# A change to a kernel

A Trainium2 kernel in Tile. Each change is traced through the code before it is run; then its result is given, and at the end why.

## The inputs

The reference program's inputs, by name, type and shape:

~~~text
x: float32 [8, 2048, 128]
adj: int32 [2048, 2048]
L0_gnn_W: float32 [128, 128]
L0_gnn_a: float32 [256, 1]
L0_gnn_node_weights: float32 [2048]
L0_gnn_node_bias: float32 [2048]
L0_gnn_ln_gamma: float32 [128]
L0_gnn_ln_beta: float32 [128]
L1_gnn_W_q: float32 [128, 128]
L1_gnn_W_k: float32 [128, 128]
L1_gnn_W_v: float32 [128, 128]
L1_gnn_W_o: float32 [128, 128]
L1_gnn_b_o: float32 [128]
L2_gnn_W_self: float32 [128, 128]
L2_gnn_b_self: float32 [128]
L2_gnn_W_neigh: float32 [128, 128]
L2_gnn_b_neigh: float32 [128]
L3_gnn_W: float32 [128, 128]
L3_gnn_a: float32 [256, 1]
~~~

## The kernel

This version passes the check below. Parts that the changes do not touch are left out, as marked.

~~~python
import math
from contextlib import ExitStack
import concourse.bass as bass
import concourse.tile as tile
from concourse import mybir
from concourse.masks import make_identity
from concourse._compat import with_exitstack
F32 = mybir.dt.float32
BF16 = mybir.dt.bfloat16
FP8 = mybir.dt.float8e4
I8 = mybir.dt.int8
I32 = mybir.dt.int32
AF = mybir.ActivationFunctionType
ALU = mybir.AluOpType
AX = mybir.AxisListType
P = 128
# ... lines 17 to 19 left out
HIGHEST = 3.0e38
UP = float(2.0**80)
# ... lines 22 to 47 left out
):
    nc = tc.nc
    B, N, F = x.shape
    T = N // P
    G = T // 4
# ... lines 53 to 55 left out
    const = pool("const", 1)
# ... lines 57 to 59 left out
    ep = pool("ep", 4)
    tp = pool("tp", 2)
    op = pool("op", 1)
    mp = pool("mp", 4)
    mg = pool("mg", 2)
    mtp = pool("mtp", 3)
    bp = pool("bp", 1)
    h0p = pool("h0p", 1)
    sp2 = pool("sp2", 1)
    hp3 = pool("hp3", 4)
# ... lines 70 to 80 left out
    count = [0]
    def new(pool_, tag, s, shape, dt=F32):
        count[0] += 1
        return pool_.tile(list(shape), dt, tag=tag, name=f"{s}_{count[0]}")
    def small(s, shape, dt=F32):
        return new(sl if s.startswith("ln_") else sm, s, s, shape, dt)
    unread = []
    held = [0]
    def psum(s, shape=(P, 4, P), dt=F32, n=1):
        while held[0] + len(unread) + n > 3:
            unread.pop(0)[0]()
        ts = [new(ps2, "ps2", s, shape, dt) for _ in range(n)]
        return ts[0] if n == 1 else ts
    def later(f):
        unread.append([f])
        return unread[-1]
    def settle(item=None):
        for u in [u for u in unread if item is None or u is item]:
# ... lines 99 to 111 left out
    def load_x(b):
        ts = []
        for g in range(G):
            t = new(xp, "x", "x", (P, 4, F))
            nc.sync.dma_start(out=t, in_=x_chunk(b, g))
            ts.append(t)
        xs[b].extend(ts)
    ident = const.tile([P, P], F32, name="ident")
    make_identity(nc, ident)
    ident_bf = const.tile([P, P], BF16, name="ident_bf")
    nc.vector.tensor_copy(ident_bf, ident)
    stack = const.tile([P, HD], F32, name="stack")
    nc.vector.tensor_reduce(
        stack, ident.rearrange("p (g d) -> p d g", g=4), AX.X, ALU.add
    )
    neg_half = const.tile([P, T], F32, name="neg_half")
    nc.gpsimd.memset(neg_half, -0.5)
    def load_w(name, ap):
        t = const.tile([P, P], F32, name=name)
        nc.scalar.dma_start(out=t, in_=ap)
        return t
    def load_row(name, ap):
# ... lines 134 to 140 stand in the diff
    wo = load_w("wo", W_o)
# ... lines 142 to 159 stand in the diff
    nc.vector.tensor_copy(cols, pcol)
    nw1 = const.tile([P, T], F32, name="nw1")
    nc.vector.tensor_scalar(nw1, cols[:, 0:T], 1.0, None, ALU.add)
    nb = cols[:, T : 2 * T]
# ... lines 164 to 176 stand in the diff
    mg_all = [
        dr.tile([P, T, n * P], FP8, tag=f"mg{k}", name=f"mg_all{k}")
        for k, (_, n) in enumerate(GROUPS)
    ]
    dv_all = dr.tile([T, P], F32, tag="dv", name="dv_all")
    hb_all = [dr.tile([P, 4, P], F32, tag=f"hb{g}", name=f"hb_all{g}") for g in range(G)]
# ... lines 183 to 192 stand in the diff
                self.add(weight * max(len(fns) / len(stages), 0.5), *fns)
        @property
        def weight(self):
            return sum(w for w, _ in self)
    def run(steps):
        for _, fns in steps:
            settle()
            for f in fns:
                f()
        settle()
    def merged(a, b, share=1.0):
        out = Steps()
        wa, wb = a.weight, b.weight
        done = 0.0
        k = 0
        for w, fns in a:
            out.add(w, *fns)
            done += w
            gone = sum(v for v, _ in b[:k])
            while k < len(b) and gone / wb < done / wa / share:
                out.add(*((b[k][0],) + tuple(b[k][1])))
                gone += b[k][0]
                k += 1
        for w, fns in b[k:]:
            out.add(w, *fns)
        return out
    def norm_stages(src, dst, relu=False):
        st = {}
        def stats(g):
            s = small("ln_s", (P, 4, 6))
            mv = small("ln_mv", (P, 4, 2))
            t = src(g)
            for k in range(4):
                nc.vector.bn_stats(s[:, k, :], t[:, k, :])
            for k in range(4):
                nc.vector.bn_aggr(mv[:, k, :], s[:, k, :])
            ve = small("ln_ve", (P, 4))
            nc.vector.tensor_scalar(ve, mv[:, :, 1], EPS, None, ALU.add)
            st[g] = (mv, ve)
        def root(g):
            mv, ve = st[g]
            r = small("ln_r", (P, 4))
            nc.gpsimd.tensor_tensor(r, ve, neg_half[:, 0:4], ALU.pow)
            st[g] = (mv, r)
        def apply(g):
            mv, r = st.pop(g)
            t, d = src(g), dst(g)
            for k in range(4):
                nc.vector.tensor_scalar(
                    d[:, k, :], t[:, k, :], mv[:, k, 0:1], r[:, k : k + 1],
                    ALU.subtract, ALU.mult,
                )
        def shift(g):
            mv, r = st[g]
            m = small("ln_m", (P, 4))
            nc.vector.scalar_tensor_tensor(m, mv[:, :, 0], -1.0, r, ALU.mult, ALU.mult)
            st[g] = (m, r)
        def apply_relu(g):
            m, r = st.pop(g)
            t, d = src(g), dst(g)
            for k in range(4):
                nc.scalar.activation(
                    d[:, k, :], t[:, k, :], AF.Relu, bias=m[:, k : k + 1], scale=r[:, k : k + 1]
                )
        return [stats, root, shift, apply_relu] if relu else [stats, root, apply]
    def turn(src, dst, func=AF.Copy, to=None):
        pt = psum("ptr")
        for k in range(4):
            nc.tensor.transpose(pt[:, k, :], src[:, k, 0:P], ident)
        def read():
            nc.scalar.activation(dst, flat(pt), func)
            if to is not None:
                nc.sync.dma_start(out=to, in_=dst)
        later(read)
    def rows_times(srcT, w, name):
        pt = psum(name)
        for k in range(4):
            nc.tensor.matmul(pt[:, k, :], srcT[:, k * P : (k + 1) * P], w, start=True, stop=True)
        return pt
    def along_free(col, dst):
        n = col.shape[1]
        pt = psum("prow", (n, P))
        nc.tensor.transpose(pt, col, ident)
        def read():
            row = small("row", (T, P))[0:n, :]
            nc.vector.tensor_copy(row, pt)
            d = new(dr2, "rowd", "rowd", (T, P))
            nc.sync.dma_start(out=d[0:n, :], in_=row)
            nc.sync.dma_start(
                out=dst, in_=d[0:n, :].rearrange("t p -> (t p)").partition_broadcast(P)
            )
        later(read)
    def gat_scores(st, g, hT, a12):
        if g == 0:
            st["s1"] = small("s1", (P, T))
            st["s2"] = small("s2", (P, T))
            st["s2a"] = small("s2a", (P, T))
            st["s2n"] = small("s2n", (P, T))
        c = slice(4 * g, 4 * g + 4)
        pc = psum("psc", (P, 4, 2))
        for k in range(4):
            nc.tensor.matmul(pc[:, k, :], hT[:, k * P : (k + 1) * P], a12, start=True, stop=True)
        def read():
            nc.vector.tensor_copy(st["s1"][:, c], pc[:, :, 0])
            nc.vector.tensor_copy(st["s2"][:, c], pc[:, :, 1])
            nc.vector.tensor_scalar(st["s2a"][:, c], st["s2"][:, c], ALPHA, None, ALU.mult)
            nc.vector.tensor_scalar(st["s2n"][:, c], st["s2"][:, c], -1.0 / UP, None, ALU.mult)
        later(read)
# ... lines 301 to 311 stand in the diff
        )
    def gat_loop(st, finish, maxima):
        steps = Steps()
        gr = {}
        def fetch(k):
            i0, n = GROUPS[k]
            gr[k] = {"mt": [], "e": {}}
        def fetch_mask(k, half):
            i0, n = GROUPS[k]
            t = new(mtp, "mt", "mg", (P, 8, n * P), FP8)
            nc.sync.dma_start(out=t, in_=mg_all[k][:, half * 8 : half * 8 + 8, :])
            gr[k]["mt"].append(t)
        def maximum(k, q):
            i0, n = GROUPS[k]
            if maxima and q < n:
                gat_maximum(st, i0 + q)
        def shifts(k):
            i0, n = GROUPS[k]
            s1 = st["s1"][:, i0 : i0 + n]
            u = small("gu", (P, 3))[:, 0:n]
            nc.vector.tensor_tensor(u, s1, st["mn"][:, i0 : i0 + n], ALU.subtract)
            m = small("gm", (P, 3))[:, 0:n]
            nc.vector.scalar_tensor_tensor(m, u, ALPHA, u, ALU.mult, ALU.max)
            cab = small("cab", (P, 6))[:, 0 : 2 * n]
            nc.vector.tensor_tensor(cab[:, 0:n], s1, m, ALU.subtract)
            nc.vector.scalar_tensor_tensor(
                cab[:, n : 2 * n], s1, ALPHA, m, ALU.mult, ALU.subtract
            )
            gr[k]["cab"] = cab
        def spread(k):
            n = GROUPS[k][1]
            t = new(abp, "ab", "ab", (P, 2 * n * P))
            along_free(gr[k]["cab"], t)
            gr[k]["a"], gr[k]["b"] = t[:, 0 : n * P], t[:, n * P : 2 * n * P]
        def ahead(k):
            if k >= len(GROUPS):
# ... lines 348 to 396 left out
        def ended(k, jp):
            if jp != T // 2 - 1:
                return
            i0, n = GROUPS[k]
# ... lines 401 to 408 left out
        for fns in ahead(0):
            steps.add(2.0, *fns)
        items = []
        for k in range(len(GROUPS)):
            items += [(k, jp) for jp in range(T // 2)] + [None]
        stages = [low, high, exps, masked, product, ended, closed]
        nxt = []
        for step in range(len(items) + len(stages) - 1):
            fns = []
            if step < len(items) and items[step]:
                k, jp = items[step]
                if jp == 0:
                    nxt = ahead(k + 1)
                if 0 < jp <= len(nxt):
                    fns += nxt[jp - 1]
            for s in reversed(range(len(stages))):
                if 0 <= step - s < len(items) and items[step - s]:
                    fns.append(lambda f=stages[s], a=items[step - s]: f(*a))
            steps.add(2.6, *fns)
        return steps
    def layer0_ahead(b):
        st, h, hT, h2T = {}, {}, {}, {}
        def load(g):
            h[g] = new(hp3, "h", "h", (P, 4, P))
            nc.sync.dma_start(out=h[g], in_=x_chunk(b, g))
        def weigh(g):
            for k in range(4):
                t = 4 * g + k
                nc.gpsimd.tensor_scalar(
                    h[g][:, k, :], h[g][:, k, :], nw1[:, t : t + 1], nb[:, t : t + 1],
                    ALU.mult, ALU.add,
                )
        def turned(g):
            hT[g] = chunk("h0T")
            turn(h.pop(g), hT[g])
        def project(g):
            if g == 0:
                st["haug"] = new(h0p, "h0", "haug", (P, T, P + 1))
                nc.gpsimd.memset(st["haug"][:, :, P : P + 1], 1.0)
            pt = rows_times(hT.pop(g), w0, "ph")
            later(lambda: nc.scalar.copy(st["haug"][:, 4 * g : 4 * g + 4, 0:P], pt))
        def hv(g):
            return st["haug"][:, 4 * g : 4 * g + 4, 0:P]
        def scale(g):
            nc.gpsimd.tensor_tensor(hv(g), hv(g), bc_mid(gam, 4), ALU.mult)
        def shift(g):
            nc.gpsimd.tensor_tensor(hv(g), hv(g), bc_mid(bet, 4), ALU.add)
        def turned2(g):
            h2T[g] = chunk("h0nT")
# ... lines 458 to 464 stand in the diff
            + norm_stages(hv, hv)
            + [scale, shift, turned2, lambda g: gat_scores(st, g, h2T.pop(g), a12_0)],
            1.0,
        )
        return st, steps
    def layer0_maxima(st):
        steps = Steps()
        st["mn"] = None
        for it in range(T):
            steps.add(1.0, lambda it=it: gat_maximum(st, it))
        return steps
    def layer0_loop(b, st, maxima=False):
        xb = xs[b]
        def finish(i0, n, acc, rec):
            hq = new(hpp, "hp", "hp", (P, 3, P))
            ex = new(hpp, "ex", "ex", (P, 3, P))
            for q in range(n):
                nc.vector.scalar_tensor_tensor(
                    hq[:, q, :], acc[:, q, 0:P], rec[:, q : q + 1], st["haug"][:, i0 + q, 0:P],
                    ALU.mult, ALU.add,
                )
            nc.scalar.activation(ex[:, 0:n, :], hq[:, 0:n, :], AF.Exp)
            def add():
                for q in range(n):
                    xg = xb[(i0 + q) // 4][:, (i0 + q) % 4, :]
                    nc.vector.scalar_tensor_tensor(xg, ex[:, q, :], 1.0, xg, ALU.min, ALU.add)
# ... lines 491 to 497 stand in the diff
        qd = [new(dr2, f"qd{g}", "qd", (P, 512)) for g in range(G)]
        kd = [new(dr2, f"kd{g}", "kd", (P, 512)) for g in range(G)]
        vd = [new(dr2, f"vd{g}", "vd", (NH, P, 4, HD)) for g in range(G)]
        attn[b] = (qd, kd, vd)
        ready[b] = 0
        def hdst(g):
            if g not in h:
                h[g] = new(hp3, "h", "h", (P, 4, P))
            return h[g]
        def turned(g):
            hT[g] = chunk("h1T")
            turn(h.pop(g), hT[g], AF.Relu)
            nc.gpsimd.tensor_tensor(xb[g], xb[g], bc_mid(bo1, 4), ALU.add)
        def project(g):
            pq = psum("pq", (P, 512))
            nc.tensor.matmul(pq, wq, hT[g], start=True, stop=True)
            def read_q():
                qs = chunk("qs")
                nc.scalar.activation(qs, pq, AF.Copy, scale=-1.0 / (math.sqrt(HD) * UP))
                nc.sync.dma_start(out=qd[g], in_=qs)
            later(read_q)
            pk = psum("pk", (P, 512))
            nc.tensor.matmul(pk, wk, hT[g], start=True, stop=True)
            def read_k():
                kc = chunk("kc")
                nc.scalar.copy(kc, pk)
                nc.sync.dma_start(out=kd[g], in_=kc)
            later(read_k)
        def project_v(g):
            pv = rows_times(hT.pop(g), wv, "pv")
            def read_v():
                vc = chunk("vc")
                nc.scalar.copy(
                    vc.rearrange("p (h k d) -> p h k d", h=NH, k=4),
                    pv.rearrange("p k (h d) -> p h k d", h=NH),
                )
                nc.sync.dma_start(
                    out=vd[g].rearrange("h p k d -> p h (k d)"),
                    in_=vc.rearrange("p (h c) -> p h c", h=NH),
# ... lines 537 to 549 stand in the diff
        hd = [new(dr2, f"hd{g}", "hd", (P, 512)) for g in range(G)]
        def hdst(g):
            if g not in h:
                h[g] = new(hp3, "h", "h", (P, 4, P))
            return h[g]
        def part0(g):
            if g == 0:
                st["hm"] = new(bp, "big", "hm", (P, T, 3, P), BF16)
# ... lines 558 to 560 left out
        def rest0(g):
            nc.vector.scalar_tensor_tensor(
                h[g], h[g], 0.0, st["hm"][:, 4 * g : 4 * g + 4, 0, :], ALU.max, ALU.subtract
            )
        def part1(g):
            nc.scalar.copy(st["hm"][:, 4 * g : 4 * g + 4, 1, :], h[g])
        def rest1(g):
            nc.vector.tensor_tensor(
                st["hm"][:, 4 * g : 4 * g + 4, 2, :], h[g],
# ... lines 570 to 581 stand in the diff
            st["mt", g, half] = t
        def gather(g, q):
            if q == 0:
                st["pa"] = new(psg, "g", "pagg", (P, 512))
            for j in range(2 * q, 2 * q + 2):
                for s in range(3):
# ... lines 588 to 595 left out
        def mean(g):
            dv = chunk("dv")
            nc.sync.dma_start(
                out=dv,
                in_=dv_all[4 * g : 4 * g + 4, :].rearrange("t p -> (t p)").partition_broadcast(P),
            )
            st["hT"] = chunk("h2T")
            nc.sync.dma_start(out=st["hT"], in_=hd[g])
            st["ag"] = chunk("agT")
            nc.vector.tensor_tensor(st["ag"], st["pa"], dv, ALU.mult)
        def combine(g):
            pt = psum("pn")
            for k in range(4):
                c = slice(k * P, (k + 1) * P)
                nc.tensor.matmul(pt[:, k, :], st["hT"][:, c], wself, start=True, stop=False)
                nc.tensor.matmul(pt[:, k, :], st["ag"][:, c], wneigh, start=False, stop=True)
            hb = chunk("hb")
            nc.sync.dma_start(out=hb, in_=flat(hb_all[g]))
            def read():
                y = chunk("y")
                nc.vector.tensor_tensor(y, flat(pt), hb, ALU.add)
                xg = flat(xb[g])
                nc.vector.scalar_tensor_tensor(xg, y, 0.0, xg, ALU.max, ALU.add)
            later(read)
        agg = Steps()
        agg.add(0.3, lambda: fetch(0, 0))
        for g in range(G):
            for q in range(8):
                fns = []
                if q == 1:
                    fns.append(lambda g=g: fetch(g, 1))
                if q == 4 and g + 1 < G:
                    fns.append(lambda g=g: fetch(g + 1, 0))
                if q == 2 and g:
                    fns.append(lambda g=g: combine(g - 1))
                fns.append(lambda g=g, q=q: gather(g, q))
# ... lines 632 to 639 stand in the diff
            if g not in h:
                h[g] = new(hp3, "h", "h", (P, 4, P))
            return h[g]
        def turned(g):
            hT[g] = chunk("h3T")
            turn(h.pop(g), hT[g], AF.Relu)
        def project(g):
            if g == 0:
                st["haug"] = new(bp, "big", "haug", (P, T, P + 1))
# ... lines 649 to 662 stand in the diff
                xg = xb[it // 4][:, it % 4, :]
                nc.vector.scalar_tensor_tensor(
                    xg, acc[:, q, 0:P], rec[:, q : q + 1], xg, ALU.mult, ALU.add
                )
                if it % 4 == 3:
                    g = it // 4
                    nc.sync.dma_start(
                        out=out[b, g * 512 : (g + 1) * 512, :].rearrange("(t p) f -> p t f", p=P),
# ... lines 671 to 677 stand in the diff
        assert ready[b] == G
        qd, kd, vd = attn[b]
        r = slice(hh * HD, (hh + 1) * HD)
        k = new(kp, "ks", "ks", (P, 512))
        v = new(kp, "vv", "vv", (P, T, HD))
        for g in range(G):
# ... lines 684 to 686 left out
    def queries(b, ib, hh):
        t = new(qp, "qr", "qr", (P, 256))
        src = attn[b][0][ib // 2][hh * HD : (hh + 1) * HD, (ib % 2) * 256 : (ib % 2) * 256 + 256]
# ... lines 690 to 692 left out
    def mask_rows(b, it):
        t = new(mp, "pm", "pm", (P, N), I8)
        nc.sync.dma_start(out=t, in_=pm_all[it])
        masks[b, it] = t
    def scores(blk, t):
        b, hh = blk["b"], blk["hh"]
        blk["sc"] = psum("sc", (P, 1024), n=2)
        held[0] += 2
        for g in range(4):
            r = slice(g * HD, (g + 1) * HD)
# ... lines 703 to 709 left out
    def masked_scores(blk, t):
        b = blk["b"]
        e = new(ep, "e", "e", (P, N))
        pm = masks[b, 2 * blk["ib"] + t]
        mh = small("amh", (P, 2))
# ... lines 715 to 720 left out
        nc.vector.tensor_tensor(blk["mn"][:, t : t + 1], mh[:, 0:1], mh[:, 1:2], ALU.min)
        blk["e"].append(e)
    def exponentials(blk, t):
        nc.scalar.activation(
            blk["e"][t], blk["e"][t], AF.Exp, scale=-1.0, bias=blk["mn"][:, t : t + 1],
            accum_out=blk["ao"]["sum"][:, t, blk["hh"] : blk["hh"] + 1],
        )
    def turned(blk, w):
        pt = psum("pt", (P, 4, 2, P))
# ... lines 730 to 735 left out
    def copied(blk, w):
        eT = new(tp, "eT", "eT", (P, 4, 256))
# ... lines 738 to 754 left out
    def finished(blk):
        pair, ib, b, ao = blk["pair"], blk["ib"], blk["b"], blk["ao"]
        p = blk["hh"] // 2
        def copy():
            ao[p] = new(op, f"oT{p}", "oT", (P, 512))
            nc.scalar.copy(ao[p], flat(pair["acc"]))
            if p == 1:
                ao["rec"] = new(op, "rec", "rec", (P, 2, P))
                inv = small("ainv", (P, 2, NH))
                nc.vector.reciprocal(inv, ao["sum"])
                nc.vector.tensor_copy(
                    ao["rec"].rearrange("p t (h d) -> p t h d", h=NH),
                    inv.unsqueeze(3).to_broadcast([P, 2, NH, HD]),
                )
        def gather():
            ao["ps"] = psum("po", (P, 2, 256))
            for h in range(NH):
                nc.tensor.matmul(
                    ao["ps"][h * HD : (h + 1) * HD, 0, :],
                    stack,
                    ao[h // 2][:, (h % 2) * 256 : (h % 2) * 256 + 256],
# ... lines 776 to 778 left out
            for t in range(2):
                nc.tensor.transpose(
                    ao["ps"][:, 1, t * P : (t + 1) * P],
                    ao["rec"][:, t, :],
                    ident,
                )
            ao["weigh"] = later(weighed)
        def inverses():
            if "rT" not in ao:
                ao["rT"] = new(op, "rT", "rT", (P, 256))
                nc.scalar.copy(ao["rT"], ao["ps"][:, 1, :])
        def weighed():
            inverses()
            ao["T"] = new(op, "aoT", "aoT", (P, 256))
            nc.vector.tensor_tensor(ao["T"], ao["ps"][:, 0, :], ao["rT"], ALU.mult)
        def back():
            pw = psum("pwo", (P, 2, P))
            for t in range(2):
                nc.tensor.matmul(
                    pw[:, t, :], ao["T"][:, t * P : (t + 1) * P], wo, start=True, stop=True
# ... lines 799 to 805 stand in the diff
            return [wait, copy]
        return [
            wait, copy, wait, gather, inverses, lambda: settle(ao["weigh"]), wait, back, wait,
            lambda: settle(ao["last"]),
        ]
    blocks = [(b, ib, hh) for b in range(B) for ib in range(N // 256) for hh in range(NH)]
    SUB = 12
    state = {"exp": None, "old": None, "older": None, "ahead": None, "pair": None, "ao": None}
    def block_steps(n):
        blk = {"e": [], "eT": {}}
        def begin():
            if n < len(blocks):
                b, ib, hh = blocks[n]
                blk.update(b=b, ib=ib, hh=hh)
                if n == 0:
                    for t in range(2):
                        mask_rows(0, t)
                    heads(0, 0)
                    state["ahead"] = queries(b, ib, hh)
                blk["q"] = state["ahead"]
                blk["mn"] = small("amn", (P, 2))
                if hh % 2 == 0:
                    state["pair"] = {}
                blk["pair"] = state["pair"]
                if hh == 0:
                    state["ao"] = {"sum": small("asum", (P, 2, NH))}
                blk["ao"] = state["ao"]
            else:
                blk["none"] = True
            state["new"] = blk
        def prefetch():
            if n + 1 < len(blocks):
                b, ib, hh = blocks[n + 1]
                if (b, hh) not in ks_t:
                    heads(b, hh)
                state["ahead"] = queries(b, ib, hh)
                if hh in (2, 3) and (ib < N // 256 - 1 or b + 1 < B):
                    b2, i2 = (b, ib + 1) if ib < N // 256 - 1 else (b + 1, 0)
                    mask_rows(b2, 2 * i2 + hh - 2)
        def real(k):
            return state[k] is not None and "none" not in state[k]
        def sub(t, s):
            def go():
                if t == 0 and s == 0:
                    begin()
# ... lines 851 to 864 left out
                if s in (3, 4) and real("old"):
                    turned(old, 2 * t + s - 3)
                if s in (4, 5) and real("old"):
                    copied(old, 2 * t + s - 4)
                if s == 2 and t == 0:
                    prefetch()
                    if real("older") and older["hh"] % 2 == 1:
                        pending.extend(finished(older))
                if pending:
                    pending.pop(0)()
                if t == 1 and s == 5:
                    state["older"], state["old"] = old, blk
# ... lines 877 to 938 stand in the diff
                lo, hi = max(i0, 4 * g), min(i0 + n, 4 * g + 4)
                if lo < hi:
                    nc.sync.dma_start(
                        out=mt_all[g][:, :, (lo - 4 * g) * P : (hi - 4 * g) * P],
                        in_=mg_all[k][:, :, (lo - i0) * P : (hi - i0) * P],
                    )
    ENGINES = {
        mybir.EngineType.PE,
        mybir.EngineType.DVE,
        mybir.EngineType.Activation,
        mybir.EngineType.Pool,
# ... lines 950 to 964 stand in the diff
        per = SUB * NH * (N // 256)
        LAG = 2 * SUB + 14
        pos = [0]
        def work(side, end):
            first = pos[0]
            side = [
                (w / len(fns), f, k == 0) for w, fns in side for k, f in enumerate(fns)
            ]
            total, done, k = sum(w for w, _, _ in side), 0.0, 0
            def one(w, f, first):
                if first:
                    settle()
                f()
                return w
            while pos[0] < end:
                mains[pos[0]]()
                pos[0] += 1
                want = total * (pos[0] - first) / (end - first)
                while k < len(side) and done <= want:
                    done += one(*side[k])
                    k += 1
            for item in side[k:]:
                one(*item)
            settle()
        sts = {}
        for b in range(B):
# ... lines 991 to 997 stand in the diff
                sts[1], pre = layer0_ahead(1)
                side.extend(pre)
                side.add(0.0, regroup)
            if b + 1 < B:
                xs[b + 1] = []
                side.insert(0 if b else len(side), (0.0, [lambda b=b: gat_rows(sts[b + 1])]))
                top = layer0_maxima(sts[b + 1])
                side.extend(merged(agg, top) if agg else top)
# ... lines 1006 to 1012 stand in the diff
                if loop3:
                    side.extend(merged(loop3, tail, 0.7))
                else:
# ... lines 1016 to 1035 stand in the diff
    "L0_gnn_W",
    "L0_gnn_a",
    "L0_gnn_node_weights",
    "L0_gnn_node_bias",
    "L0_gnn_ln_gamma",
    "L0_gnn_ln_beta",
    "L1_gnn_W_q",
# ... lines 1043 to 1054 left out
def kernel(**inputs):
# ... lines 1056 to 1062 left out
    for name in _INS:
        a = _np.ascontiguousarray(inputs[name])
        arrays[f"in_{name}_dram"] = a
        args.append(
            nc.dram_tensor(
# ... lines 1068 to 1070 left out
    for i, (shape, dtype) in enumerate(_OUTS):
        dt = _mybir.dt.from_np(_np.dtype(dtype))
        args.append(nc.dram_tensor(f"out_{i}_dram", shape, dt, kind="ExternalOutput").ap())
# ... lines 1074 to 1078 left out
~~~

## The check

Each version is built for the chip and then run in the instruction-level simulator with its race detector on. The run must end, and the outputs must be finite and agree with the reference within bounds. A version can fail by a data race, a semaphore race, a deadlock, NaN or inf, wrong values, a read of memory that it has not written, or a refusal by the build. The simulator fills memory that was never written with NaN and refuses most reads of bytes that still belong to an earlier tile. Tile gives a tile its slot at its first write; tiles of one tag take their slots in the order in which the code first writes them, while other ready work may be reordered; a deadlock over slots is found when the kernel is built.

## Change 1, to the kernel above

~~~diff
--- before.py
+++ after.py
@@ -134,7 +134,15 @@
         t = const.tile([P, P], F32, name=name)
         nc.scalar.dma_start(out=t, in_=ap.partition_broadcast(P))
         return t
+    NR = 2 * T + 4
+    rows = const.tile([NR, P], F32, name="rows")
+    nc.scalar.dma_start(out=rows[0:T], in_=node_w.rearrange("(t p) -> t p", p=P))
+    nc.scalar.dma_start(out=rows[T : 2 * T], in_=node_b.rearrange("(t p) -> t p", p=P))
+    nc.scalar.dma_start(out=rows[2 * T : 2 * T + 2], in_=a0.rearrange("(c f) o -> c (f o)", c=2))
+    nc.scalar.dma_start(out=rows[2 * T + 2 : NR], in_=a3.rearrange("(c f) o -> c (f o)", c=2))
     w0 = load_w("w0", W0)
+    gam = load_row("gam", ln_g)
+    bet = load_row("bet", ln_b)
     wq = load_w("wq", W_q)
     wk = load_w("wk", W_k)
     wv = load_w("wv", W_v)
@@ -142,18 +150,9 @@
     wself = load_w("wself", W_self)
     wneigh = load_w("wneigh", W_neigh)
     w3 = load_w("w3", W3)
-    gam = load_row("gam", ln_g)
-    bet = load_row("bet", ln_b)
     bo1 = load_row("bo1", b_o)
     bself = load_row("bself", b_self)
     bneigh = load_row("bneigh", b_neigh)
-    nc.vector.tensor_scalar(bo1, bo1, -1.0, None, ALU.add)
-    NR = 2 * T + 4
-    rows = const.tile([NR, P], F32, name="rows")
-    nc.scalar.dma_start(out=rows[0:T], in_=node_w.rearrange("(t p) -> t p", p=P))
-    nc.scalar.dma_start(out=rows[T : 2 * T], in_=node_b.rearrange("(t p) -> t p", p=P))
-    nc.scalar.dma_start(out=rows[2 * T : 2 * T + 2], in_=a0.rearrange("(c f) o -> c (f o)", c=2))
-    nc.scalar.dma_start(out=rows[2 * T + 2 : NR], in_=a3.rearrange("(c f) o -> c (f o)", c=2))
     cols = const.tile([P, NR], F32, name="cols")
     pcol = psum("pcol", (P, NR))
     nc.tensor.transpose(pcol, rows, ident[:NR, :NR])
@@ -164,13 +163,15 @@
     a12_0 = cols[:, 2 * T : 2 * T + 2]
     a12_3 = cols[:, 2 * T + 2 : NR]
     w3T = const.tile([P, P], F32, name="w3T")
-    pw3 = psum("pw3", (P, P))
-    nc.tensor.transpose(pw3, w3, ident)
-    nc.vector.tensor_copy(w3T, pw3)
     wa3 = const.tile([P, 2], F32, name="wa3")
-    pwa = psum("pwa", (P, 2))
-    nc.tensor.matmul(pwa, w3, a12_3, start=True, stop=True)
-    nc.vector.tensor_copy(wa3, pwa)
+    def late_constants():
+        nc.vector.tensor_scalar(bo1, bo1, -1.0, None, ALU.add)
+        pw3 = psum("pw3", (P, P))
+        nc.tensor.transpose(pw3, w3, ident)
+        nc.vector.tensor_copy(w3T, pw3)
+        pwa = psum("pwa", (P, 2))
+        nc.tensor.matmul(pwa, w3, a12_3, start=True, stop=True)
+        nc.vector.tensor_copy(wa3, pwa)
     GROUPS = [(0, 3), (3, 3), (6, 3), (9, 3), (12, 2), (14, 2)]
     pm_all = [dr.tile([P, N], I8, tag=f"pm{it}", name=f"pm_all{it}") for it in range(T)]
     mt_all = [dr.tile([P, T, 512], FP8, tag=f"mt{g}", name=f"mt_all{g}") for g in range(G)]
@@ -183,10 +184,11 @@
     class Steps(list):
         def add(self, weight, *fns):
             self.append((weight, fns))
-        def skewed(self, n, stages, weight):
+        def skewed(self, items, stages, weight):
+            n = len(items)
             for step in range(n + len(stages) - 1):
                 fns = [
-                    (lambda f=stages[s], i=step - s: f(i))
+                    (lambda f=stages[s], i=items[step - s]: f(i))
                     for s in reversed(range(len(stages)))
                     if 0 <= step - s < n
                 ]
@@ -301,11 +303,12 @@
     def gat_rows(st):
         st["s2b"] = new(sp2, "s2b", "s2b", (P, N))
         along_free(st["s2n"], st["s2b"])
-    def gat_maximum(st, it):
+    def gat_maximum(st, it, pm=None):
         if st.get("mn") is None:
             st["mn"] = small("mn", (P, T))
-        pm = new(mg, "pm", "pmg", (P, N), I8)
-        nc.sync.dma_start(out=pm, in_=pm_all[it])
+        if pm is None:
+            pm = new(mg, "pm", "pmg", (P, N), I8)
+            nc.sync.dma_start(out=pm, in_=pm_all[it])
         dump = new(op, "dump", "dump", (P, N), BF16)
         nc.vector.tensor_tensor_reduce(
             dump, st["s2b"], pm, UP, HIGHEST, ALU.add, ALU.min, st["mn"][:, it : it + 1]
@@ -458,7 +461,7 @@
             turn(hv(g), h2T[g])
         steps = Steps()
         steps.skewed(
-            G,
+            range(G),
             [load]
             + norm_stages(lambda g: h[g], lambda g: h[g], relu=True)
             + [weigh, turned, project]
@@ -491,7 +494,7 @@
                     nc.vector.scalar_tensor_tensor(xg, hq[:, q, :], 0.0, xg, ALU.max, ALU.add)
             return [add]
         return gat_loop(st, finish, maxima)
-    attn, ready = {}, {}
+    attn, ready, summed = {}, {}, []
     def before_attention(b):
         xb = xs[b]
         h, hT = {}, {}
@@ -537,13 +540,13 @@
                 )
                 ready[b] += 1
             later(read_v)
-        steps = Steps()
-        steps.skewed(
-            G,
-            norm_stages(lambda g: xb[g], hdst) + [turned, project, project_v],
-            1.0,
-        )
-        return steps
+        def some(gs):
+            steps = Steps()
+            steps.skewed(
+                gs, norm_stages(lambda g: xb[g], hdst) + [turned, project, project_v], 1.0
+            )
+            return steps
+        return some
     def layer2(b):
         xb = xs[b]
         st, h = {}, {}
@@ -570,12 +573,16 @@
                 st["hm"][:, 4 * g : 4 * g + 4, 1, :], ALU.subtract,
             )
             del h[g]
-        steps = Steps()
-        steps.skewed(
-            G,
-            norm_stages(lambda g: xb[g], hdst) + [part0, rest0, part1, rest1],
-            4.0,
-        )
+        def some(gs):
+            def begin(g):
+                assert summed.count((b, g)) == 2
+            steps = Steps()
+            steps.skewed(
+                gs,
+                [begin] + norm_stages(lambda g: xb[g], hdst) + [part0, rest0, part1, rest1],
+                4.0,
+            )
+            return steps
         def fetch(g, half):
             t = new(mtp, "mt", "mt", (P, 8, 512), FP8)
             nc.sync.dma_start(out=t, in_=mt_all[g][:, half * 8 : half * 8 + 8, :])
@@ -632,8 +639,8 @@
                 agg.add(0.3, *fns)
             agg.add(0.3, lambda g=g: mean(g))
         agg.add(1.0, lambda: combine(G - 1))
-        return steps, agg
-    def layer3(b):
+        return some, agg
+    def layer3(b, last=False):
         xb = xs[b]
         st, h, hT = {}, {}, {}
         def hdst(g):
@@ -649,14 +656,41 @@
                 nc.gpsimd.memset(st["haug"][:, :, P : P + 1], 1.0)
             pt = rows_times(hT[g], w3T, "ph3")
             later(lambda: nc.scalar.copy(st["haug"][:, 4 * g : 4 * g + 4, 0:P], pt))
+        def score(g):
+            gat_scores(st, g, hT.pop(g), wa3)
+        def fetch(g):
+            st["pm", g] = new(ep, "e", "pmq", (P, T, 512), I8)
+            for it in range(T):
+                nc.sync.dma_start(
+                    out=st["pm", g][:, it, :], in_=pm_all[it][:, g * 512 : (g + 1) * 512]
+                )
+        def rows(g):
+            if g == 0:
+                st["s2b"] = new(sp2, "s2b", "s2b", (P, N))
+                st["mnq"] = small("mnq", (P, T, G))
+            c = slice(g * 512, (g + 1) * 512)
+            along_free(st["s2n"][:, 4 * g : 4 * g + 4], st["s2b"][:, c])
+        def maxima(g, q):
+            for it in range(4 * q, 4 * q + 4):
+                dump = new(op, "dump", "dump", (P, 512), BF16)
+                nc.vector.tensor_tensor_reduce(
+                    dump, st["s2b"][:, g * 512 : (g + 1) * 512], st["pm", g][:, it, :],
+                    UP, HIGHEST, ALU.add, ALU.min, st["mnq"][:, it, g : g + 1],
+                )
+        def least(g):
+            if g == G - 1:
+                st["mn"] = small("mn", (P, T))
+                nc.vector.tensor_reduce(st["mn"], st["mnq"], AX.X, ALU.min)
+        stages = norm_stages(lambda g: xb[g], hdst) + [turned, project, score]
         pre = Steps()
-        pre.skewed(
-            G,
-            norm_stages(lambda g: xb[g], hdst)
-            + [turned, project, lambda g: gat_scores(st, g, hT.pop(g), wa3)],
-            1.0,
-        )
-        pre.add(1.0, lambda: gat_rows(st))
+        if last:
+            stages = [fetch] + stages + [rows] + [
+                lambda g, q=q: maxima(g, q) for q in range(4)
+            ] + [least]
+            pre = [[(1.0, [lambda f=f, g=g: f(g)]) for f in stages] for g in range(G)]
+        else:
+            pre.skewed(range(G), stages, 1.0)
+            pre.add(1.0, lambda: gat_rows(st))
         def finish(i0, n, acc, rec):
             for q in range(n):
                 it = i0 + q
@@ -671,7 +705,7 @@
                         in_=xb[g],
                     )
             return []
-        return pre, gat_loop(st, finish, True)
+        return pre, gat_loop(st, finish, not last)
     pending = []
     ks_t, vv_t, masks = {}, {}, {}
     def heads(b, hh):
@@ -799,7 +833,10 @@
                 )
             k = 2 * (ib % 2)
             xg = xs[b][ib // 2][:, k : k + 2, :]
-            ao["last"] = later(lambda: nc.vector.tensor_tensor(xg, pw, xg, ALU.add))
+            def add():
+                nc.vector.tensor_tensor(xg, pw, xg, ALU.add)
+                summed.append((b, ib // 2))
+            ao["last"] = later(add)
         def wait():
             pass
         if p == 0:
@@ -877,62 +914,56 @@
             return go
         return [sub(t, s) for t in range(2) for s in range(6)]
     nsum = const.tile([P, T], F32, name="nsum")
-    def mask_steps():
-        steps = Steps()
-        st = {}
-        def one(it):
-            at = new(ep, "e", "adj", (P, N), I32)
-            nc.sync.dma_start(out=at, in_=adj[it * P : (it + 1) * P, :])
-            nb01 = new(op, "dump", "nb01", (P, N), BF16)
-            nc.vector.tensor_scalar(nb01, at, 0.0, None, ALU.is_gt)
-            pmt = new(mp, "pm", "pmt", (P, N), I8)
-            nc.scalar.activation(
-                pmt, nb01, AF.Copy, scale=-64.0, bias=64.0, accum_out=nsum[:, it : it + 1]
-            )
-            nc.sync.dma_start(out=pm_all[it], in_=pmt)
-            gk = next(k for k, (i, n) in enumerate(GROUPS) if i <= it < i + n)
-            i0, n = GROUPS[gk]
-            if it == i0:
-                st["m"] = new(ep, "e", "mst", (P, T, n * P), FP8)
-            c = (it - i0) * P
-            for g in range(T // 8):
-                pt = psum("pmask", (P, 8, P), BF16)
-                for k in range(8):
-                    jt = g * 8 + k
-                    nc.tensor.transpose(pt[:, k, :], nb01[:, jt * P : (jt + 1) * P], ident_bf)
-                dst = st["m"][:, g * 8 : (g + 1) * 8, c : c + P]
-                if g == 0:
-                    nc.vector.tensor_copy(dst, pt, saturate=False)
-                else:
-                    nc.scalar.copy(dst, pt, saturate=False)
-            if it == i0 + n - 1:
-                nc.sync.dma_start(out=mg_all[gk], in_=st["m"])
-        for it in range(T):
-            steps.add(5.0, lambda it=it: one(it))
-        def degrees():
-            cnt = const.tile([P, T], F32, name="cnt")
-            nc.vector.tensor_scalar(cnt, nsum, -1.0 / 64.0, float(N), ALU.mult, ALU.add)
-            has = const.tile([P, T], F32, name="has")
-            nc.vector.tensor_scalar(has, cnt, 0.0, None, ALU.is_gt)
-            deg = const.tile([P, T], F32, name="deg")
-            nc.vector.tensor_scalar(deg, cnt, 1.0, None, ALU.max)
-            dinv = const.tile([P, T], F32, name="dinv")
-            nc.vector.reciprocal(dinv, deg)
-            pt = psum("pdv", (T, P))
-            nc.tensor.transpose(pt, dinv, ident)
-            row = small("row", (T, P))
-            nc.vector.tensor_copy(row, pt)
-            nc.sync.dma_start(out=dv_all, in_=row)
-            for g in range(G):
-                hb = new(hp3, "h", "hbs", (P, 4, P))
-                for k in range(4):
-                    nc.vector.scalar_tensor_tensor(
-                        hb[:, k, :], bneigh, has[:, 4 * g + k : 4 * g + k + 1], bself,
-                        ALU.mult, ALU.add,
-                    )
-                nc.sync.dma_start(out=hb_all[g], in_=hb)
-        steps.add(5.0, degrees)
-        return steps
+    nb01, pmt, mst = {}, {}, {}
+    def mask_turned(it):
+        at = new(ep, "e", "adj", (P, N), I32)
+        nc.sync.dma_start(out=at, in_=adj[it * P : (it + 1) * P, :])
+        nb01[it] = new(tp, "eT", "nb01", (P, N), BF16)
+        nc.vector.tensor_scalar(nb01[it], at, 0.0, None, ALU.is_gt)
+        gk = next(k for k, (i, n) in enumerate(GROUPS) if i <= it < i + n)
+        i0, n = GROUPS[gk]
+        if it == i0:
+            mst[gk] = new(ep, "e", "mst", (P, T, n * P), FP8)
+        c = (it - i0) * P
+        for g in range(T // 8):
+            pt = psum("pmask", (P, 8, P), BF16)
+            for k in range(8):
+                jt = g * 8 + k
+                nc.tensor.transpose(pt[:, k, :], nb01[it][:, jt * P : (jt + 1) * P], ident_bf)
+            def read(g=g, pt=pt):
+                nc.scalar.copy(mst[gk][:, g * 8 : (g + 1) * 8, c : c + P], pt, saturate=False)
+                if g == 1 and it == i0 + n - 1:
+                    nc.sync.dma_start(out=mg_all[gk], in_=mst[gk])
+            later(read)
+    def mask_raised(it):
+        pmt[it] = new(mp, "pm", "pmt", (P, N), I8)
+        nc.scalar.activation(
+            pmt[it], nb01.pop(it), AF.Copy, scale=-64.0, bias=64.0,
+            accum_out=nsum[:, it : it + 1],
+        )
+        nc.sync.dma_start(out=pm_all[it], in_=pmt[it])
+    def degrees():
+        cnt = const.tile([P, T], F32, name="cnt")
+        nc.vector.tensor_scalar(cnt, nsum, -1.0 / 64.0, float(N), ALU.mult, ALU.add)
+        has = const.tile([P, T], F32, name="has")
+        nc.vector.tensor_scalar(has, cnt, 0.0, None, ALU.is_gt)
+        deg = const.tile([P, T], F32, name="deg")
+        nc.vector.tensor_scalar(deg, cnt, 1.0, None, ALU.max)
+        dinv = const.tile([P, T], F32, name="dinv")
+        nc.vector.reciprocal(dinv, deg)
+        pt = psum("pdv", (T, P))
+        nc.tensor.transpose(pt, dinv, ident)
+        row = small("row", (T, P))
+        nc.vector.tensor_copy(row, pt)
+        nc.sync.dma_start(out=dv_all, in_=row)
+        for g in range(G):
+            hb = new(hp3, "h", "hbs", (P, 4, P))
+            for k in range(4):
+                nc.vector.scalar_tensor_tensor(
+                    hb[:, k, :], bneigh, has[:, 4 * g + k : 4 * g + k + 1], bself,
+                    ALU.mult, ALU.add,
+                )
+            nc.sync.dma_start(out=hb_all[g], in_=hb)
     def regroup():
         for k, (i0, n) in enumerate(GROUPS):
             for g in range(G):
@@ -950,15 +981,53 @@
     }
     with tc.manual_schedule(engines=ENGINES):
         st0, pre = layer0_ahead(0)
+        first = Steps()
+        def mask(it):
+            first.add(0.0, lambda: mask_turned(it))
+            first.add(0.0, lambda: mask_raised(it))
+        for k, step in enumerate(pre):
+            first.append(step)
+            if k in (4, 8, 12, 16):
+                mask((k - 4) // 4)
+        first.add(0.0, lambda: gat_rows(st0))
         xs[0] = []
+        first.add(0.0, lambda: mask_turned(4))
+        first.add(0.0, late_constants)
+        for it in range(6):
+            first.add(0.0, lambda it=it: gat_maximum(st0, it, pmt.pop(it)))
+            if it == 0:
+                first.add(0.0, lambda: mask_raised(4))
+            if it == 1:
+                mask(5)
+        run(first)
         load_x(0)
-        masks_all = mask_steps()
-        early, late = Steps(masks_all[:10]), Steps(masks_all[10:])
-        rest = merged(early, pre)
-        rest.add(1.0, lambda: gat_rows(st0))
-        rest.extend(merged(layer0_loop(0, st0, True), late, 0.35))
-        rest.extend(before_attention(0))
-        run(rest)
+        loop = layer0_loop(0, st0)
+        quarters = [before_attention(0)]
+        beside = {}
+        def put(at, *fns):
+            for k, f in enumerate(fns):
+                beside.setdefault(at + k, []).append(f)
+        start = len(loop) - 9 * len(GROUPS) - 6
+        for it in range(6, T):
+            k, q = ((it - 6) // 3, (it - 6) % 3) if it < 12 else (2 + (it - 12) // 2, it % 2)
+            put(
+                start + 9 * k + 3 * q,
+                lambda it=it: mask_turned(it),
+                lambda it=it: mask_raised(it),
+                lambda it=it: gat_maximum(st0, it, pmt.pop(it)),
+            )
+        put(start + 9 * 4, degrees)
+        queue = []
+        for k, step in enumerate(loop):
+            run([step])
+            if k in beside:
+                run([(0.0, beside[k])])
+            for g, group in enumerate((1, 2, 3, 5)):
+                if k == start + 9 * group + 13:
+                    queue.extend(quarters[0]([g]))
+            if queue:
+                run([queue.pop(0)])
+        run(queue)
         mains = []
         for n in range(len(blocks) + 2):
             mains.extend(block_steps(n))
@@ -991,7 +1060,7 @@
             side = Steps()
             if b >= 1:
                 pre2, agg = layer2(b - 1)
-                side.extend(pre2)
+                side.extend(pre2(range(G)))
                 pre3, loop3 = layer3(b - 1)
             else:
                 agg = pre3 = loop3 = None
@@ -1006,7 +1075,7 @@
                 side.add(0.0, lambda b=b: load_x(b + 1))
                 loop0 = layer0_loop(b + 1, sts[b + 1])
                 side.extend(merged(loop0, pre3, 0.85) if pre3 else loop0)
-                tail = before_attention(b + 1)
+                tail = before_attention(b + 1)(range(G))
                 if 0 < b < B - 2:
                     sts[b + 2], pre0 = layer0_ahead(b + 2)
                     tail.extend(pre0)
@@ -1016,20 +1085,26 @@
                     side.extend(tail)
             else:
                 side.extend(agg + pre3 + loop3)
+                pre2, agg = layer2(B - 1)
+                side.extend(pre2(range(G - 1)))
             if b == 0:
                 work(side, per - SUB - 2)
                 sts[2], side = layer0_ahead(2)
             work(side, (b + 1) * per + LAG if b + 1 < B else len(mains))
         assert not pending
-        pre2, agg = layer2(B - 1)
-        pre3, loop3 = layer3(B - 1)
-        rest = Steps(pre2)
-        ahead = list(pre3)
+        pre3, loop3 = layer3(B - 1, True)
+        ahead, queue = list(pre2([G - 1])), []
+        rest = Steps()
         for k, step in enumerate(agg):
             rest.append(step)
-            if k > 13 and k % 9 == 5:
+            if ahead:
                 rest.append(ahead.pop(0))
-        run(rest + ahead + loop3)
+            if queue:
+                rest.append(queue.pop(0))
+            if k > 9 and k % 9 == 3:
+                queue.extend(pre3[k // 9 - 1])
+        assert not ahead
+        run(rest + queue + pre3[G - 1] + loop3)
 _INS = [
     "x",
     "adj",
~~~

### Trace

1. Hunks in order.
 - `rows`, `gam`, `bet` load earlier. The `bo1`, `w3T` and `wa3` work moves into `late_constants`.
 - `skewed` takes a list of items. `gat_maximum` may take a `pm` tile.
 - `before_attention` and `layer2` return `some(gs)`. `summed` gets an assert in `begin`.
 - `layer3(last=True)` adds `pmq` (pool `ep`, tag "e"), `mnq`, quarter maxima, and `pre3` as four lists.
 - `mask_steps` is split into `mask_turned` (`adj`, `mst` in "e"; `nb01` in "eT") and `mask_raised` (`pmt` in "pm").
 - The start is rescheduled with `beside` and `queue`.
 - The tail runs `pre2(range(G - 1))` beside attention, then weaves `pre2([G - 1])` and the `pre3` quarters into `agg`.

2. Constants. Is `bo1`, `wa3` or `w3T` read before `late_constants`? `bo1` is read in `turned` of `before_attention`, `wa3` and `w3T` in layer 3. All follow `run(first)`, which contains it. `a12_0`, `gam`, `bet` and `w0` are set before layer 0. Closed.

3. "pm" slots (`mp`, 4). `mask(0..3)` fills four. Then come `gat_maximum(0)`, `mask_raised(4)`, `gat_maximum(1)`, `mask(5)`. Each new `pmt` follows the last reader of the oldest one, on engines that do not wait on it. From `it`=6, each tile is raised at +1 and consumed at +2. Closed.

4. "eT" and "e". `nb01` is 2048*2 = 4096 bytes, and `eT` is 4*256*4 = 4096. `adj` is 8192, `mst` at most 16*384 = 6144, `pmq` 16*512 = 8192. With four "e" slots the order is `adj0`, `mst0`, `adj1`, `adj2`, `adj3`, `mst1`. `mst0` is stored at `it`=2, before `mst1` at 3. Nothing grows.

5. Masks against loop 0. The items number 6*9 = 54 and the extra steps 6, so `start` is the first item step.
 - Group 2 needs rows 6..8. Their maxima land at `start`+2, +5, +8, while `ahead(2)` begins at `start`+10.
 - Group 3: rows 9..11 are done at `start`+17, and `ahead(3)` begins at +19.
 - Group 4: done at +23, begins at +28. Group 5: done at +32, begins at +37.
 - `mg_all[2]` is stored by the read of `mask_turned(8)`, queued at `start`+6 and settled by the next `run`.
 
 Each mask is there before its fetch.

6. `before_attention` quarters. Group 1's last item reaches `closed` at 9+7+6 = +22, which is 9*1+13. That step runs before the queue is extended, and x chunk 0 holds rows 0..3, covered by groups 0 and 1. Chunk 3 waits for group 5 at +58 of 60. The body of `closed` is left out; the printed counts agree with it.

7. `begin` assert. `per` = 12*4*8 = 384 and `LAG` = 38. In the last batch the side work ends with `pre2(range(3))`, weight 10*4 = 40 of roughly 270. It therefore starts near relative step 350. Chunk 2 needs `ib`=5, whose `finished` list starts near step 302 and drains ten entries, about 312. The assert holds. The `hm` of this batch is first written after `loop3` of the former batch, so the "big" slot is free by then.

8. Tail, numbered by `agg` index k. `agg[0]` is `fetch(0, 0)`, and gathers for g=0 are k=1..8, with `mean(0)` at 9. g=1 is 10..17 and mean 18; g=2 is 19..26 and 27; g=3 is 28..35 and 36; the last `combine` is 37. `ahead` = `pre2([3])` has eight stages: `begin`, `stats`, `root`, `apply`, `part0`, `rest0`, `part1`, `rest1`, appended after `agg[0]`..`agg[7]`. Does each `hm` slice exist before its gather? `agg[7]` is q=6, with `for j in range(2 * q, 2 * q + 2)` giving j=12,13 and `for s in range(3)`. `rest1(3)`, which writes `hm[:, 12:16, 2, :]`, is appended only after `agg[7]`. The operand lines of `gather` are left out, but j and s match the two middle indices of `hm`. If they are used so, the matmul for s=2 at j=12,13 reads bytes of `hm` not yet written. This is a likely fault, visible when those matmuls execute.

9. `pre3[0]` is queued at k=12 (`k > 9 and k % 9 == 3`) and popped from k=13: `fetch` 13, `stats` 14, `root` 15, `apply` 16, `turned` 17, `project` 18. `project(0)` does `st["haug"] = new(bp, "big", "haug", (P, T, P + 1))` and then `nc.gpsimd.memset(st["haug"][:, :, P : P + 1], 1.0)`. `bp` is `pool("bp", 1)`, and `hm` is `new(bp, "big", "hm", (P, T, 3, P), BF16)`. Who still reads `hm`? Every g gathers all j, so reads continue through k=35. The memset therefore waits for a release that the TensorE matmuls of k=19..35 must give.

10. Can TensorE reach k=35 while the memset waits? The next quarter is queued at k=21 and popped from 22.
 - `root(1)` is at k=24: `nc.gpsimd.tensor_tensor(r, ve, ...)`, behind the waiting memset on GpSimd. The Trainium skill's PSUM page gives that queue as strict FIFO.
 - `apply(1)` on VectorE, k=25, needs `r` from it.
 - `turned(1)`, k=26, has TensorE transpose `h[1]`, the output of `apply(1)`.
 - Matmuls start in program order, and the g=3 gathers at k=28..35 come after that transpose.
 
 The cycle is memset haug -> release of `hm` -> gather(3, 7) -> transpose of `h[1]` -> `apply(1)` -> `root(1)` -> memset haug. It does not depend on PSUM slots.

11. Might reordering break it? The code stands in `tc.manual_schedule(engines=ENGINES)`, whose set lists PE, DVE, Activation and Pool, so the written order is what those engines take. In the former version only `pre3` steps 0, 1 and 2 entered `agg` (k=14, 23, 32). `project` came in skewed step 5 at the earliest or, counted without `fetch`, index 4, after the gathers either way. The old spacing kept `haug` behind `hm`; the new one does not.

12. Remaining places. Quarter maxima: `maxima` covers `it` 0..15 over q=0..3, and `least` takes the minimum over G after the last quarter. A minimum of quarter minima equals the full minimum. `pmq` needs one "e" slot per quarter, and attention's "e" tiles are finished. `along_free` with n=4 uses `d[0:n, :]`, 512 values matching `s2b[:, c]`. These close.

13. Weighing. Two faults stand in the tail. The single "big" slot makes a circular wait on the written engine order, and such a slot deadlock is found when the kernel is built. The early gather of `hm` would show only in the run, and part of its operand text is unseen. The slot cycle should be met first, so the forecast is a deadlock, with a read of unwritten memory as the runner-up.

Verdict before the run: it deadlocks (chance of passing: 4 in 100).

### Result

The version deadlocked.

~~~text
DeadlockException: Deadlock detected!
Tile haug_9868_47070 (needed by I-47071, InstMemset from kernel.py::656) is waiting for a slot of tag 'big' of pool 'bp' (bufs=1); all of that tag's slots are held by hm_9815_46752.
Tile mg_10014_47608 (needed by I-47609, InstDMACopy from kernel.py::325) is waiting for a slot of tag 'mt' of pool 'mtp' (bufs=3); all of that tag's slots are held by mg_10004_47583, mt_9893_47157, mt_9911_47243.
If the tiles on a line above must be live at the same time, raise bufs= for their tag or give some of them another tag.
  line 1149, in kernel: with _tile.TileContext(nc) as tc:
~~~

## Trying a fix

Steps 9 and 10 found it: `haug_9868_47070` waits for `hm_9815_46752`; the `mg_10014_47608` line follows from the stalled gathers. One count is off: `pre3[1]` is popped from k=26, its transpose at k=30, still before `gather(3, 7)`. Step 8's early gather is mended too.

~~~diff
--- before.py
+++ after.py
@@ -653,5 +653,6 @@
         def project(g):
             if g == 0:
-                st["haug"] = new(bp, "big", "haug", (P, T, P + 1))
+                where = (h0p, "h0") if last else (bp, "big")
+                st["haug"] = new(*where, "haug", (P, T, P + 1))
                 nc.gpsimd.memset(st["haug"][:, :, P : P + 1], 1.0)
             pt = rows_times(hT[g], w3T, "ph3")
@@ -1097,7 +1098,7 @@
         rest = Steps()
         for k, step in enumerate(agg):
-            rest.append(step)
             if ahead:
                 rest.append(ahead.pop(0))
+            rest.append(step)
             if queue:
                 rest.append(queue.pop(0))
~~~

The last layer 3 takes the slot of layer 0's `haug`, equal in shape and idle after the last `layer0_loop`, so the memset no longer waits for `hm` and no pool grows. `rest1(3)` now precedes `agg[7]`, the first gather with j=12. The risk left is the newly reached tail: `h3T` chunks now share time with `dv`, `h2T`, `agT` and `hb`, and the slot count behind `chunk` is left out. A pass is likely. Chance of passing: 80 in 100.

The patched version passed the check.

The run confirms that the patch cures the slot cycle for the check: `haug` leaves the "big" slot, and what the change set beside `agg` from `pre3` stays there: quarter 0 (k=13 to 25) and the first 12 of the 13 stages of quarter 1 (k=26 to 37). Quarters 2 and 3 come after `agg`, as they did before the patch. It was not run on a chip. No run tested the reorder before `agg[7]` alone, and the fault it answers rests on left-out `gather` operands, so "mended too" is likely, not proven. No printed overlap is given up; each step of `pre2([G - 1])` only moves ahead of its `agg` step.

## Why change 1 failed

The rule that decides, from the check text and the message, is that a tile's first write waits for a free slot of its tag. With all of that tag's slots held, a wait closes into a deadlock when the written engine order, kept here by `tc.manual_schedule`, puts a remaining use of each old tile behind an instruction that itself waits, directly or through other engines, for that write. Before the change only three `pre3` steps entered `agg`, and `project` came after the gathers, so `haug` followed the last read of `hm`.

On a chip. The build stops while the instructions are being ordered, so no program exists and nothing reaches a chip.

The trace in hindsight. The forecast was right. Steps 9 and 10 decided it, with the one-slot "big" tag and the loop back through GpSimd.

Step 10 is false in "popped from 22" and in "`root(1)` is at k=24", "k=25" and "k=26". Each quarter has 13 stages, so quarter 0 drains at k=13 to 25: `root(1)` is at 28, `apply(1)` at 29, `turned(1)` at 30. The gathers at k=31 to 35 follow the transpose, not all of "k=28..35"; the cycle still closes.

Step 8 rested partly on left-out `gather` operands; its fault is likely, no run showed it, and the reorder in the patched version removes it. Step 7 is false in "weight 10*4 = 40 of roughly 270": `skewed` multiplies 4.0 by `max(len(fns) / len(stages), 0.5)`, and with at most 3 of 8 stages in a step each of the ten steps weighs 2, so 20 in all. The start then falls later than "near relative step 350", and the assert still holds. Step 5 says "settled by the next `run`"; the `run` that queues the read already ends with `settle()`, so the store is issued within that same `run`. Step 6 relied on the unseen body of `closed`. Step 1 is too wide in weaving "the `pre3` quarters into `agg`": `pre3[2]`, queued at k=30, is not popped before `agg` ends, and `pre3[G - 1]` is appended after it. Step 11 leaves `project` at "skewed step 5" or "index 4"; the former stage list had no `fetch`, so it was index 4.

To carry over. When a later stage is moved forward beside a loop, check for each tag it shares with that loop, where all slots can be held at once, whether a held tile's last use is written before the new tile's first write or, if not, whether that use can be reached while the write waits. Count every queued stage when placing the steps.
